# A change to a kernel

A Trainium2 kernel in raw Bass. Each change is traced through the code before it is run; then its result is given, and at the end why.

## The inputs

From the reference program:

~~~python
kernel_name = 'mk_early_fusion_d2_tok_img768_r4_841083'
~~~

The reference program's inputs, by name, type and shape:

~~~text
x: float32 [64, 3, 64, 64]
txt: float32 [64, 32, 192]
L0_tok_conv_w: float32 [192, 3, 16, 16]
L0_tok_conv_b: float32 [192]
L0_tok_pos_table: float32 [1024, 192]
L0_attn_ln1_w: float32 [192]
L0_attn_ln1_b: float32 [192]
L0_attn_ln2_w: float32 [192]
L0_attn_ln2_b: float32 [192]
L0_attn_decay: float32 [192]
L0_attn_first: float32 [192]
L0_attn_Wk_a: float32 [192, 192]
L0_attn_Wv_a: float32 [192, 192]
L0_attn_Wr_a: float32 [192, 192]
L0_attn_Wo_a: float32 [192, 192]
L0_attn_Wk_f: float32 [768, 192]
L0_attn_Wv_f: float32 [192, 768]
L0_attn_Wr_f: float32 [192, 192]
L0_ffn_w_fc: float32 [768, 192]
L0_ffn_b_fc: float32 [768]
L0_ffn_w_proj: float32 [192, 768]
L0_ffn_b_proj: float32 [192]
L0_ffn_alpha_e: float32 [3]
L0_ffn_alpha_r: float32 [3]
L1_attn_w_in: float32 [576, 192]
L1_attn_w_out: float32 [192, 192]
L1_ffn_router_w: float32 [8, 192]
L1_ffn_w1: float32 [8, 512, 192]
L1_ffn_w2: float32 [8, 192, 512]
~~~

## The kernel

This version passes the check below. Parts that the changes do not touch are left out, as marked.

~~~python
from contextlib import ExitStack
import numpy as np
import concourse.bass as bass
from concourse import mybir
F32 = mybir.dt.float32
BF16 = mybir.dt.bfloat16
U32 = mybir.dt.uint32
I32 = mybir.dt.int32
ALU = mybir.AluOpType
ACT = mybir.ActivationFunctionType
AX = mybir.AxisListType
RMAX = bass.bass_isa.ReduceOp.max
RADD = bass.bass_isa.ReduceOp.add
P = 128
B, T, C = 64, 48, 192
TP, TX = 16, 32
HC = C // 2
NG, GB = 8, 8
GT = GB * T
NT = 3 * NG
KC = 768 // P
HID = 768
HCH = HID // P
ROWS = GB + GB // 2
# ... lines 25 to 27 left out
NH, DH = 12, 16
MAGIC = 12582912.0
EMBEDS, RATIOS = (96, 144, 192), (2, 3, 4)
NE, ID = 8, 512
# ... lines 32 to 37 left out
NBLK = 2 * B * T // P + NE - 1
# ... lines 39 to 41 left out
NP = B // 2
PP = 112
# ... lines 44 to 52 left out
    def did(self, ins):
        self.n += 1
        ins.then_inc(self.sem, 1)
# ... lines 56 to 63 left out
    def did(self, ins):
        self.n += 1
        ins.then_inc(self.sem, 1)
# ... lines 67 to 75 left out
def program(nc, a, out, X_rows, Y_rows):
    ctx = ExitStack()
    with ctx:
        def sb(name, shape, dt=F32, scope=ctx):
            return scope.enter_context(nc.sbuf_tensor(name, shape, dt))
# ... lines 81 to 91 left out
        PS = ctx.enter_context(nc.psum_tensor("PS", [P, 8, 512], F32))
# ... lines 93 to 95 left out
        ident = sb("ident", [P, P])
        identb = sb("identb", [P, P], BF16)
        neghalf = sb("neghalf", [P, 16])
        SC = sb("SC", [P, 26])
# ... lines 100 to 106 left out
        LA = sb("LA", [P, LASIZE], F32, lower)
# ... lines 108 to 112 left out
        with EarlySems() as early:
# ... lines 114 to 119 left out
            attend(nc, straight, early, a, sem, sb, PS, SC, ident, identb, ones, Q, K, V, XT, MX, LA, wf, wout, Qi, KMX, CX)
        channel_norm(nc, straight, sem, sb, PS, SC, H, ident, identb, ones, neghalf, XT, CX, Qi, wout, LA)
        lower.close()
        moe = ExitStack()
        with moe:
# ... lines 125 to 127 left out
                      "to": sb("rows_to", [P, NBLK], U32, moe)}
            PR = sb("PR", [P, NT, NE], F32, moe)
# ... lines 130 to 133 left out
            route(nc, straight, passed, a, sem, sb, PS, H, ident, neghalf, W1, W2, PR, ONE, imp, blocks, X_rows)
            experts(nc, straight, passed, sem, sb, PS, ident, W1, W2, PR, ONE, imp, GK, blocks, X_rows, Y_rows, H, out)
def mix_and_expand(nc, straight, passed, a, sem, sb_, PS, H, ident, identb, ones, neghalf, win, wmax, SC, LAST, LA, Q, K, V,
                   XT, MX, wf):
    scope = ExitStack()
    with scope:
        def sb(name, shape, dt=F32):
            return sb_(name, shape, dt, scope)
        used = [0]
        def low(p, shape):
            n, o = int(np.prod(shape)), used[0]
            used[0] = o + n
            assert used[0] <= LASIZE
            v = LA[0:p, o:o + n]
            names = "abc"[0:len(shape)]
            return v if len(shape) == 1 else v.rearrange("p (%s) -> p %s" % (" ".join(names), " ".join(names)),
                                                         **dict(zip(names[1:], shape[1:])))
        px = low(P, [KC, P])
# ... lines 152 to 166 stand in the diff
        hmask = sb("hmask", [P, HCH, 9])
        gc = sb("gc", [P, 3, HCH])
        gp_ = sb("gp_", [P, HCH, 9])
        cut = sb("cut", [P, 1])
        bfc = sb("bfc", [P, HCH])
        bpr = sb("bpr", [P, C])
        Wf = low(P, [2 * ROWS, TS])
        hc = sb("hc", [P, 3, 3, C])
# ... lines 175 to 183 stand in the diff
        M = low(P, [1 + 2 * ROWS * TS])
        A = low(P, [1 + 2 * ROWS * TS])
        Bd = low(P, [1 + 2 * ROWS * TS])
        E1 = low(P, [2 * ROWS, TS])
        E2 = low(P, [2 * ROWS, TS])
# ... lines 189 to 192 left out
        YP = sb("YP", [P, ROWS, TP])
        YX = sb("YX", [P, ROWS, TX])
# ... lines 195 to 209 left out
        g0 = gl[:, :, :].rearrange("p m t -> p (m t)").rearrange("p (k n) -> p k n", k=3)
        MM = N1[:, 2, :, :]
        hg = cw[:, :, :].rearrange("p (e j) c -> p e j c", e=2)
        top = sb("top", [P, 4, NG])
        vp4 = sb("vp4", [P, NT])
        rs4 = sb("rs4", [P, NT])
# ... lines 216 to 221 stand in the diff
            return ps.rearrange("p k (j c) -> p (k j) c", c=256)[:, 0:3, 0:C]
        def flat(ap):
            return ap.rearrange("p r t -> p (r t)")
        def before(buf):
            v = buf[:, 1:1 + 2 * ROWS * TS].rearrange("p (r t) -> p r t", t=TS)
# ... lines 227 to 232 left out
            return px[:, :, :]
        def first_slot(g):
            return slot(DOWN if g == 1 else FIRST_TURN)
        def embedding(g):
            return slot(DOWN if g == 1 else ATTN)[:, 1, 256:256 + C]
        s = {n: sem("p1_" + n) for n in (
            "first", "second", "text0", "text1", "text2", "conv_w", "positions", "kvr_w", "mix_w", "alphas", "late", "win_in", "decfirst", "consts", "setup", "embedded",
            "var1", "var2", "var3", "rstd1", "rstd2", "rstd3", "x0", "norm1", "norm2", "norm3",
            "turned1", "turned2", "turned3", "hT", "hT2", "xf", "kvr", "k_in", "v_in", "r_in", "m", "e1p", "d2",
# ... lines 242 to 248 stand in the diff
        END, EARLY = NG - 1, NG - 2
        def opened(g):
            return (2, 0, 3) if g == END else (1, 2, 3)
        def ffn_slot(g):
            return 0 if g == END else 3
        def last_slot(g):
            return 0 if g else 2
        def value_rows(ps):
            return ps[0:HC].rearrange("p k (j c) -> p (k j) c", c=256)[:, :, 0:C]
        with nc.Block() as block:
            @block.sync
# ... lines 260 to 265 stand in the diff
                    load(hc[:, g % 3, 1:3, :], a["text"][g], "text%d" % (g % 3))
                patches(0)
                load(cw[:, :, :], a["conv_w"], "conv_w")
                text(0)
                patches(1)
                text(1)
                load(cb[:, :], a["conv_b"].to_broadcast([P, C]), "positions")
# ... lines 273 to 294 stand in the diff
                    row = h // 2 % 2 * (HC // 2) + h // 4 * DH
                    load(wf[h % 6 * DH:h % 6 * DH + DH, h // 6, :], a["w_out"][row:row + DH, h % 2, :], "wout_in")
                for g in range(2, NG):
                    sp.wait_ge(s["embedded"], g if g > 2 else 1)
# ... lines 299 to 303 left out
            def _(gp):
                def once(ins):
                    ins.then_inc(s["consts"], 1)
# ... lines 307 to 313 left out
                gp.wait_ge(s["consts"], 7)
# ... lines 315 to 372 left out
                inverse(FFN, "var3", "rstd3", END)
                last_inverses(2, three(EARLY))
                last_inverses(3, three(END))
            @block.tensor
            def _(pe):
# ... lines 378 to 402 stand in the diff
                        pe.wait_ge(s["relu0"], (g - 2) * HCH + 2)
                    turn(hn, first_slot(g), "turned1")
                def keys_values_receptance(g):
# ... lines 406 to 435 stand in the diff
                    turn(hx, slot(ffn_slot(g)), "turned3")
# ... lines 437 to 455 stand in the diff
                        pe.wait_ge(s["w1_ready"], 3 * HCH)
                    if g == END:
                        pe.wait_ge(s["h2"], END)
                    for j in range(3):
                        for m in range(HCH):
# ... lines 461 to 464 left out
                def mix_turn(g):
                    pe.wait_ge(s["norm2"], g * 3 + 3)
                    turn(hx, slot(MIX_TURN), "turned2")
                def mix_up(g):
                    pe.wait_ge(s["hT2"], g * 2 + 2)
                    if g == 0:
# ... lines 471 to 483 stand in the diff
                    elif g == END:
# ... lines 485 to 494 stand in the diff
                    for j in range(3):
                        for m in range(HCH):
                            mm = pe.matmul(slot(DOWN)[:, j // 2, (j % 2) * 256:(j % 2) * 256 + C],
                                           kf[:, m, j * P:(j + 1) * P], wvf[:, m, :],
                                           start=m == 0, stop=m == HCH - 1)
                    mm.then_inc(s["down"], 1)
                def last_turn(g):
                    pe.wait_ge(s["norm4"], g * 3 + 3)
                    if g == 0:
                        pe.wait_ge(s["relu0"], EARLY * HCH + HCH)
                    elif g == 1:
                        pe.wait_ge(s["gelu"], END * HCH + 4)
# ... lines 507 to 513 left out
                def queries_keys(g, k):
                    pe.wait_ge(s["xg"], g * 4 + 4)
                    if g == 0 and k == 0:
                        pe.wait_ge(s["h1"], END)
# ... lines 518 to 526 left out
                def last_values(g):
                    if g == 0:
                        pe.wait_ge(s["gate"], END)
# ... lines 530 to 533 left out
                    for q in range(4):
                        for c in range(2):
                            mm = pe.matmul(slot(V4_SLOT)[0:HC, q // 2, (q % 2) * 256:(q % 2) * 256 + C],
                                           XT[:, c, g * GT + 2 * q * T:g * GT + 2 * (q + 1) * T],
                                           win[:, c, 2 * C:3 * C], start=c == 0, stop=c == 1)
                    mm.then_inc(s["v4"], 1)
                pe.wait_ge(s["conv_w"], 16)
                embed(0)
# ... lines 542 to 548 stand in the diff
                        pe.wait_ge(s["k_in"], (i + 2) * 2)
                        embed(i + 2)
                    if 1 <= i:
# ... lines 552 to 591 left out
            def _(act):
                def mirrored(g, w, ps, dst, got):
                    act.wait_ge(s["kvr"], g * 3 + w + 1)
                    act.activation(dst[:, 0:ROWS, 1:TS], rows(ps)[:, 0:ROWS, 0:T], ACT.Identity
                                   ).then_inc(s[got], 1)
                    act.activation(dst[:, ROWS:2 * ROWS, 1:TS], rows(ps)[:, 0:ROWS, T - 1::-1],
                                   ACT.Identity).then_inc(s[got], 1)
# ... lines 599 to 607 left out
                def receptance(g):
                    act.wait_ge(s["kvr"], g * 3 + 3)
# ... lines 610 to 614 left out
                def decays(g):
                    act.wait_ge(s["e1p"], g + 1)
                    for (src, _), (dst, k) in zip(halves(EV), halves(E1)):
                        act.activation(dst, src, ACT.Exp, bias=rate[:, 0, k:k + 1]).then_inc(s["e1"], 1)
# ... lines 619 to 626 left out
                def first_norms(g):
                    act.wait_ge(s["rstd1"], 4 * g + 4)
                    for j in range(3):
                        t = g * 3 + j
                        act.activation(hn[:, j, :], hc[:, g % 3, j, :], ACT.Identity, scale=rs0[:, t:t + 1],
                                       bias=nm0[:, t:t + 1]).then_inc(s["norm1"], 1)
                def first_inputs(g):
                    for j in range(3):
                        t = g * 3 + j
                        act.activation(x0[:, g % 2, j, :], hc[:, g % 3, j, :], ACT.Identity,
                                       scale=rs[:, FIRST, t:t + 1], bias=nm[:, FIRST, t:t + 1]).then_inc(s["x0"], 1)
                def first_turned(g):
                    act.wait_ge(s["turned1"], g + 1)
                    if g == 1:
                        act.wait_ge(s["kvr"], 3)
# ... lines 642 to 659 stand in the diff
                        act.activation(gl[:, m, :], slot(opened(g)[m // 2])[:, m % 2, 0:GT], ACT.Gelu_apprx_tanh,
                                       bias=bfc[:, m:m + 1]).then_inc(s["gelu"], 1)
                def relu_squared(g):
                    for m in range(HCH):
                        act.wait_ge(s["up"], g * HCH + m + 1)
                        act.activation(kf[:, m, :], slot(UP[m // 2])[:, m % 2, 0:GT], ACT.Relu
                                       ).then_inc(s["relu0"], 1)
                        act.wait_ge(s["relu0"], g * HCH + m + 1)
                        act.activation(kf[:, m, :], kf[:, m, :], ACT.Square).then_inc(s["relu"], 1)
                def gates(g):
                    act.wait_ge(s["gatemm"], g + 1)
                    act.activation(gate[:, :, :], tiles(slot(GATE)), ACT.Tanh, scale=0.5).then_inc(s["gate"], 1)
                def last_turned(g):
                    act.wait_ge(s["turned4"], g + 1)
                    for c in range(2):
                        for j0, j1, t0, t1 in ((0, P, 0, TP), (P, GT, TP, T)):
                            act.activation(XT[:, c, g * GT:(g + 1) * GT].rearrange("p (b t) -> p b t", t=T)[:, :, t0:t1],
                                           slot(last_slot(g))[0:HC, c, j0:j1].rearrange("p (b t) -> p b t", t=t1 - t0),
                                           ACT.Copy).then_inc(s["xg"], 1)
                def queries_keys_in(g, k):
                    if g == 0 and k == 0:
                        act.wait_ge(s["y"], NG * 2)
                    for h in range(2):
                        act.wait_ge(s["qk"], g * 4 + 2 * k + h + 1)
                        act.activation((Q, K)[k][:, h, g * GT:(g + 1) * GT], slot(QK_SLOTS[k])[0:HC, h, 0:GT], ACT.Copy,
                                       scale=wmax[0:HC, 2:3]).then_inc(s["qk_in"], 1)
                def last_values_in(g):
                    act.wait_ge(s["v4"], g + 1)
                    act.activation(V[:, g * 4:(g + 1) * 4, :], value_rows(slot(V4_SLOT)), ACT.Copy,
# ... lines 689 to 695 stand in the diff
                first_inputs(1)
                act.wait_ge(s["setup"], 1)
                for i in range(-1, END):
# ... lines 699 to 744 left out
            def _(v):
                st = straight.on(v)
                def one(ins):
                    st.did(ins)
                    st.settle()
# ... lines 750 to 758 left out
                def apply(n, g, src, rstd, ready):
                    v.wait_ge(s[rstd], g + 1)
                    for j in range(3):
                        t = g * 3 + j
                        v.tensor_scalar(hx[:, j, :], src[:, j, :], mean[:, n, t, 0:1], rs[:, n, t:t + 1],
                                        ALU.subtract, ALU.mult).then_inc(s[ready], 1)
# ... lines 765 to 770 left out
                def place(g):
                    v.wait_ge(s["text%d" % (g % 3)], g // 3 * 16 + 16)
                    v.wait_ge(s["embedded"], g + 1)
# ... lines 774 to 784 left out
                def finished(g):
                    v.wait_ge(s["turned2"], NG if g == EARLY else g + 1)
                    if g == END:
                        v.wait_ge(s["turned3"], END)
# ... lines 789 to 807 left out
                    v.tensor_tensor(EX[:, 0, :, :], mf, MM[:, :, :], ALU.subtract).then_inc(s["mm"], 1)
                    v.tensor_tensor(EX[:, 1, :, :], mb, MM[:, :, :], ALU.subtract).then_inc(s["mm"], 1)
# ... lines 810 to 812 left out
                def mixed(g):
# ... lines 814 to 818 left out
                    if g:
                        v.tensor_tensor(x2b[:, :, :], H[:, three(g - 1), :], bcast(bpr[:, :], 3, 1), ALU.add
                                        ).then_inc(s["x2b"], 1)
                        v.wait_ge(s["turned3"], EARLY if g == END else g)
# ... lines 823 to 833 left out
                def products(g):
                    af, ab = before(A)
# ... lines 836 to 869 left out
                def last_norm(g):
                    v.wait_ge(s["rstd4s"], max(1, g - EARLY + 2))
# ... lines 872 to 880 left out
                def largest(g, k):
                    v.wait_ge(s["qk_in"], g * 4 + 2 * k + 2)
                    st.did(v.tensor_reduce(top[0:HC, k, g:g + 1], (Q, K)[k][:, :, g * GT:(g + 1) * GT], AX.XY, ALU.max,
                                           apply_absolute_value=True))
                def largest_value(g):
                    v.wait_ge(s["v4_in"], g + 1)
# ... lines 887 to 893 stand in the diff
                    for j, r in enumerate(RATIOS):
                        for i, e in enumerate(EMBEDS):
                            st.did(v.tensor_scalar(g0[:, i, 0:r * e], g0[:, i, 0:r * e], aij[:, i, j:j + 1], None,
                                                   ALU.add))
                        st.settle()
                    one(v.tensor_tensor(gp_[:, :, :], hmask[:, :, :],
                                        bcast(aij[:, :, :].rearrange("p i j -> p (i j)"), HCH, 1), ALU.mult))
# ... lines 901 to 916 stand in the diff
                            v.tensor_scalar(w1[:, m, e0:e1], w1[:, m, e0:e1], gc[:, i, m:m + 1], None,
                                            ALU.mult).then_inc(s["w1_ready"], 1)
                    one(v.tensor_reduce(alpha[:, 0, :], aij[:, :, :], AX.X, ALU.add))
# ... lines 920 to 925 left out
                def project_largest():
# ... lines 927 to 929 left out
                    v.wait_ge(s["win_in"], 16)
# ... lines 931 to 941 left out
                st.did(v.memset(g0[:, :, :], 0.0))
                st.did(v.memset(top[:, :, :], 0.0))
                st.did(v.memset(MX[:, :], 0.0))
                v.wait_ge(s["positions"], 16 * (GB + 1))
                one(v.tensor_tensor(pos[:, :], pos[:, :], cb[:, :], ALU.add))
                place(0)
                first_moments(0)
                v.wait_ge(s["decfirst"], 16)
                one(v.tensor_scalar(rate[:, :, :], dec[:, :, :], 1.0 / T, None, ALU.mult))
                for k, (r0, r1) in enumerate(((0, GB), (GB, ROWS))):
                    for d in range(2):
                        st.did(v.tensor_scalar(Wf[:, d * ROWS + r0:d * ROWS + r1, :],
                                               Wf[:, d * ROWS + r0:d * ROWS + r1, :], rate[:, 0, k:k + 1], None,
                                               ALU.add))
                st.settle()
                v.wait_ge(s["consts"], 12)
                one(v.memset(Wf[:, :, 0:1], 3 * NEG))
                v.sem_inc(s["setup"], 1)
# ... lines 960 to 987 left out
                v.wait_ge(s["embedded"], NG)
# ... lines 989 to 1015 left out
def attend(nc, straight, early, a, sem, sb_, PS, SC, ident, identb, ones, Q, K, V, XT, MX, LA, wf, wout, Qi, KMX, CX):
    scope = ExitStack()
    with scope:
        def sb(name, shape, dt=F32):
            return sb_(name, shape, dt, scope)
# ... lines 1021 to 1025 left out
        E = LA[:, 0:NS * SETW].rearrange("p (a n) -> p a n", a=NS)
        RS = sb("RS", [P, NS, 2 * NH])
        Vbd = sb("Vbd", [PP, B, C], BF16)
        low = sb("low", [P, NP * C // 2])
# ... lines 1030 to 1034 left out
        odd = sb("odd", [HC, 1])
# ... lines 1036 to 1047 left out
        def rows(n):
            return E[0:PP, n, :].rearrange("p (r n) -> p r n", n=T)
# ... lines 1050 to 1053 left out
        with nc.Block() as block:
# ... lines 1055 to 1072 left out
            def _(pe):
                def scores(turn):
# ... lines 1075 to 1083 left out
                    for slot in range(2):
                        for e in range(2):
                            b = 4 * n + 2 * slot + e
                            tok = slice(b * T, b * T + T)
# ... lines 1088 to 1095 left out
                def move(r):
# ... lines 1097 to 1100 left out
                    for e in range(2):
                        for o in range(2):
                            src = Vi[:, r, :].rearrange("p (k o n) -> p k o n", o=2, n=DH)[:, :, o, :]
                            dst = PS[0:PP, 6 + r % 2, e * C:(e + 1) * C].rearrange(
# ... lines 1105 to 1158 left out
            def _(act):
                def keys(i):
                    act.activation(K[:, :, chunk(i)], K[:, :, chunk(i)], ACT.Identity, scale=SC[0:HC, F_K:F_K + 1],
                                   bias=SC[0:HC, F_M:F_M + 1]).then_inc(s["k_magic"], 1)
                def odd_keys(i):
                    act.wait_ge(s["k_magic"], i + 1)
                    act.activation(KM[:, 1, :, chunk(i)], K[:, :, chunk(i)], ACT.Identity, scale=masks[:, 1:2],
                                   bias=odd[:, 0:1]).then_inc(s["k_odd"], 1)
                def moved(r):
                    act.wait_ge(s["moved"], r + 1)
                    act.activation(Vbd[:, 2 * r:2 * r + 2, :], PS[0:PP, 6 + r % 2, 0:2 * C].rearrange(
                        "p (e n) -> p e n", e=2), ACT.Copy).then_inc(s["vbd"], 1)
                def steps(n):
                    act.wait_ge(s["scores"], NS + n + 1)
                    act.activation(E[0:PP, n, :].rearrange("p (k n) -> p k n", k=3), score_banks(n), ACT.Identity,
                                   scale=SC[0:PP, F_SCORE:F_SCORE + 1], bias=SC[0:PP, F_M:F_M + 1]
# ... lines 1175 to 1187 left out
                def contexts(g):
                    act.wait_ge(s["used"], 2 * g + 2)
                    act.activation(CX[:, :, g * GT:(g + 1) * GT], context_banks(g), ACT.Copy).then_inc(s["cx"], 1)
# ... lines 1191 to 1217 left out
            def _(v):
                st = straight.on(v)
                def one(ins):
                    st.did(ins)
                    st.settle()
# ... lines 1223 to 1236 left out
                def over_partitions(k, src, dst, op):
                    v.tensor_scalar(diag[:, :], ident[:, :], src, None, ALU.mult).then_inc(s["diag"], 1)
                    v.wait_ge(s["spread"], k)
                    one(v.tensor_reduce(dst, PS[:, 7, 0:P], AX.X, op))
                def row_maxima(n):
# ... lines 1242 to 1244 left out
                    v.tensor_reduce(rm[0:PP, n % 4, :], rows(n), AX.X, ALU.max).then_inc(s["rowmax"], 1)
                def row_sums(n):
                    v.wait_ge(s["exp"], n + 1)
                    v.tensor_reduce(sums_of(n), rows(n), AX.X, ALU.add).then_inc(s["sums"], 1)
                def weights(n):
                    v.tensor_tensor(rows(n), rows(n), bcast(sums_of(n), T, 2), ALU.mult).then_inc(s["prod"], 1)
                def integers(n):
# ... lines 1252 to 1254 left out
                    dst = Ai[:, n % 2, :, :].rearrange("p k (o n) -> p k o n", o=2)[:, :, :, 0:T]
                    src = E[0:PP, n, :].rearrange("p (k o n) -> p k o n", o=2, n=T)
# ... lines 1257 to 1351 left out
def channel_norm(nc, straight, sem, sb_, PS, SC, H, ident, identb, ones, neghalf, XT, CX, cT, wout, LA):
    scope = ExitStack()
    with scope:
        def sb(name, shape, dt=F32):
            return sb_(name, shape, dt, scope)
# ... lines 1357 to 1359 left out
        Y = LA[0:HC, 0:2 * B * T].rearrange("p (c n) -> p c n", c=2)
# ... lines 1361 to 1367 left out
        def part(x, g):
            return x[:, :, g * GT:(g + 1) * GT]
        def banks(g):
            return PS[0:HC, 2 * (g % 3):2 * (g % 3) + 2, 0:GT]
        with nc.Block() as block:
# ... lines 1373 to 1403 left out
            def _(act):
                def context_magic(g):
                    act.activation(part(CX, g), part(CX, g), ACT.Identity, scale=SC[0:HC, F_CTX:F_CTX + 1],
                                   bias=SC[0:HC, F_M:F_M + 1]).then_inc(s["c_magic"], 1)
# ... lines 1408 to 1433 left out
            def _(v):
                st = straight.on(v)
                def one(ins):
                    st.did(ins)
                    st.settle()
# ... lines 1439 to 1500 left out
                def rounded(g):
                    v.wait_ge(s["rn_magic"], g + 1)
                    src = part(Y, g).rearrange("p c (b t) -> p c b t", t=T)
# ... lines 1504 to 1517 left out
def route(nc, straight, passed, a, sem, sb_, PS, H, ident, neghalf, W1, W2, PR, ONE, imp, blocks, X_rows):
    scope = ExitStack()
    with scope:
        def sb(name, shape, dt=F32):
            return sb_(name, shape, dt, scope)
# ... lines 1523 to 1545 left out
        t1 = sb("t9", [P, 6, NT])
        cand = sb("cand", [P, NT, NE])
        rest = sb("rest", [P, NT, NE])
# ... lines 1549 to 1552 left out
        slot = sb("slot", [P, 3, CHOICES])
# ... lines 1554 to 1556 left out
        A = sb("A9", [P, CHOICES, P], BF16)
# ... lines 1558 to 1562 left out
        with nc.Block() as block:
            @block.sync
            def _(sp):
                def load(dst, src):
                    sp.dma_start(dst, src).then_inc(s["weights"], 16)
# ... lines 1568 to 1635 left out
            def _(act):
                def apply(q):
                    act.wait_ge(s["shifted"], q + 1)
                    for t in range(q * QT, (q + 1) * QT):
                        act.activation(X[:, t, :], H[:, t, :], ACT.Identity, scale=rstd[:, t:t + 1],
                                       bias=shift[:, t:t + 1]).then_inc(s["applied"], 1)
# ... lines 1642 to 1659 left out
            def _(v):
                st = straight.on(v)
                def one(ins):
                    st.did(ins)
                    st.settle()
# ... lines 1665 to 1694 left out
                def choose(h):
# ... lines 1696 to 1704 left out
                    src = PR
                    for k in range(2):
# ... lines 1707 to 1712 left out
                        if k == 0:
                            one(v.scalar_tensor_tensor(rest[:, r, :], ONE[:, 0, r, :], -2.0, PR[:, r, :], ALU.mult,
                                                       ALU.add))
                            src = rest
# ... lines 1717 to 1774 left out
                st.did(v.tensor_tensor(blocks["to"][:, :], bt[:, 4, :], bt[:, 1, :], ALU.add))
# ... lines 1776 to 1805 left out
        def sb(name, shape, dt=F32):
            return sb_(name, shape, dt, scope)
# ... lines 1808 to 1814 left out
        hT = sb("hT10", [P, 2, ID])
        yb = sb("yb", [P, 2, C])
        yk = sb("yk", [P, 2, NT, C])
        def part(q):
            return slice(q * QT, (q + 1) * QT)
# ... lines 1820 to 1869 left out
                def up(b, par):
                    pe.wait_ge(s["xT"], b + 1)
                    pe.wait_ge(s["weights"], b + 1)
                    if not static(b) or b >= 2:
                        pe.wait_ge(s["silu"], b - 1)
                    def out(m):
                        return PS[:, 2 + 2 * par + m // 2, (m % 2) * P:(m % 2 + 1) * P]
                    for m in range(2):
                        for half in range(2):
                            k = 2 * half + m
                            pe.matmul(out(k), Wb[:, par, k * P:(k + 1) * P], xT[:, par, 1 - half, :],
                                      start=True, stop=False, skip_group_check=True)
                        for half in range(2):
                            r = slice(64 * half, 64 * half + 64)
                            mm = pe.matmul(out(2 * half + m), Wb[r, par, ID + m * P:ID + (m + 1) * P],
                                           xT[r, par, half, :], start=False, stop=True, skip_group_check=True)
                    mm.then_inc(s["up"], 1)
# ... lines 1887 to 1992 left out
    wo = i["L1_attn_w_out"].T.reshape(3, 2, 2, DH, C).transpose(2, 1, 0, 3, 4)
# ... lines 1994 to 2022 left out
    rows = [nc.dram_tensor(n, shape, F32, kind="Internal").ap()
            for n, shape in (("x_rows", (NE * ROOM, C + 1)), ("y_rows", (2 * B * T, C)))]
# ... lines 2025 to 2031 left out
~~~

## The check

Each version is built for the chip and then run in the instruction-level simulator with its race detector on. The run must end, and the outputs must be finite and agree with the reference within bounds. A version can fail by a data race, a semaphore race, a deadlock, NaN or inf, wrong values, a read of memory that it has not written, or a refusal by the build. The simulator fills memory that was never written with NaN and refuses most reads of bytes that still belong to an earlier tile. The race detector takes semaphore waits and drains, with what follows from them, as order. Queue order serves between TensorE's matmuls and transposes, except in the row-tile case below; on another engine it does not order a compute instruction's write after an earlier compute instruction's read, whatever the distance. It also counts as data races, when nothing orders them, two engines on one PSUM bank and 32-partition quadrant, reads included; two matmuls from different row tiles of one tiling mode into one bank and quadrant; and two Pool instructions in which different Q7 cores both read or both write the same 16 partitions, the cores being counted from each operand's start partition. A wait on an engine's compute instruction covers its earlier compute instructions. Most reads of SBUF or PSUM bytes last written under another tensor's name are refused, padding included.

## Change 1, to the kernel above

~~~diff
--- before.py
+++ after.py
@@ -152,15 +152,15 @@
         cw = sb("cw", [P, KC, C])
         pos = sb("pos", [P, C])
         cb = sb("cb", [P, C])
-        lnv = sb("lnv", [HC, 4, 2])
-        wkvr = low(HC, [2, 3 * C]).rearrange("p c (w n) -> p c w n", w=3)
+        lnv = sb("lnv", [P, 4, 2])
+        wkvr = low(P, [5, C])
         wo = sb("wo", [P, 2, C])
-        wkf = sb("wkf", [HC, 2, HID])
-        wrf = sb("wrf", [HC, 2, C])
+        wkf = sb("wkf", [P, HID + HID // 2])
+        wrf = sb("wrf", [P, 2, C])
         wvf = sb("wvf", [P, HCH, C])
         dec = sb("dec", [P, 2, 2])
         rate = sb("rate", [P, 2, 2])
-        w0 = sb("w0", [HC, 2, HID])
+        w0 = sb("w0", [P, HID + HID // 2])
         w1 = sb("w1", [P, HCH, C])
         alpha = sb("alpha", [P, 2, 3])
         aij = sb("aij", [P, 3, 3])
@@ -175,9 +175,9 @@
         x0 = sb("x0", [P, 2, 3, C])
         hn = sb("hn", [P, 3, C])
         hx = sb("hx1", [P, 3, C])
-        hT = low(HC, [2, GT])
-        hT2 = sb("hT2", [HC, 2, GT])
-        xf = sb("xf", [HC, 2, GT])
+        hT = low(P, [2, GT])
+        hT2 = sb("hT2", [P, 2, GT])
+        xf = sb("xf", [P, 2, GT])
         KK = low(P, [2 * ROWS, TS])
         VV = low(P, [2 * ROWS, TS])
         SR = low(P, [ROWS, T])
@@ -216,6 +216,12 @@
         FIRST, MIXED, FFN = 0, 1, 2
         def slot(k):
             return PS[:, 2 * k:2 * k + 2, :]
+        def rest(odd):
+            return slice(0, 64) if odd else slice(64, P)
+        def wide(w, odd):
+            return w[:, 0:HID].rearrange("p (k e n) -> p k e n", e=2, n=P)[:, :, odd, :]
+        def narrow(w, odd):
+            return w[rest(odd), HID:HID + HID // 2].rearrange("p (k n) -> p k n", n=P)
         def rows(ps):
             return ps.rearrange("p k (r t) -> p (k r) t", t=64)
         def tiles(ps):
@@ -242,7 +248,7 @@
             "e1", "e2", "ev", "mm", "ex", "b_scan", "a_scan", "dpart", "y", "attn", "x1", "xh", "up", "relu0",
             "relu", "gatemm", "gate", "down", "ff", "h1", "x2b", "upf", "gelu", "downf", "h2", "w0_ready", "w1_ready", "wmaxes",
             "wmax_all", "var4s", "rstd4s", "norm4", "turned4", "xg", "wout_in", "qk", "qk_in", "v4", "v4_in")}
-        NL = 6
+        NL = 14
         K_SLOT, V_SLOT, R_SLOT, ATTN, MIX_TURN, FIRST_TURN = 0, 1, 2, 0, 0, 2
         UP, GATE, DOWN, CLOSE = (2, 3, 0), 1, 3, 1
         QK_SLOTS, V4_SLOT = (3, 2), 1
@@ -260,6 +266,15 @@
             def _(sp):
                 def load(dst, src, ready):
                     sp.dma_start(dst, src).then_inc(s[ready], 16)
+                def split(dst, src, ready):
+                    def columns(odd):
+                        return src.rearrange("p c (k e n) -> p c k e n", e=2, n=P)[:, :, :, odd, :]
+                    load(wide(dst, 0)[0:HC], columns(0)[:, 0], ready)
+                    load(wide(dst, 0)[HC:P], columns(0)[0:P - HC, 1], ready)
+                    load(wide(dst, 1)[0:P - HC], columns(1)[64:HC, 0], ready)
+                    load(wide(dst, 1)[P - HC:P], columns(1)[:, 1], ready)
+                    load(narrow(dst, 0), columns(0)[P - HC:HC, 1], ready)
+                    load(narrow(dst, 1), columns(1)[0:64, 0], ready)
                 def patches(g):
                     load(patch(g), a["patches"][g], "second" if g == 1 else "first")
                 def text(g):
@@ -273,22 +288,32 @@
                 for k in range(GB):
                     load(pos[TP * k:TP * (k + 1), :], a["pos"], "positions")
                 load(dec[:, :, :], a["decfirst"], "decfirst")
-                load(lnv[:, :, :], a["ln"], "kvr_w")
-                load(wkvr[:, :, :, :], a["w_kvr"], "kvr_w")
+                for dst, src in ((lnv[0:HC, :, 0], a["ln"][:, :, 0]), (lnv[HC:P, :, 0], a["ln"][0:P - HC, :, 1]),
+                                 (lnv[0:P - HC, :, 1], a["ln"][64:HC, :, 0]), (lnv[P - HC:P, :, 1], a["ln"][:, :, 1]),
+                                 (wkvr[0:HC, 0:3:2, :], a["w_kvr"][:, 0, 0:3:2, :]),
+                                 (wkvr[HC:P, 0:3:2, :], a["w_kvr"][0:P - HC, 1, 0:3:2, :]),
+                                 (wkvr[0:P - HC, 1, :], a["w_kvr"][64:HC, 0, 1, :]),
+                                 (wkvr[P - HC:P, 1, :], a["w_kvr"][:, 1, 1, :]),
+                                 (wkvr[64:P, 3:5, :], a["w_kvr"][P - HC:HC, 1, 0:3:2, :]),
+                                 (wkvr[0:64, 3, :], a["w_kvr"][0:64, 0, 1, :])):
+                    load(dst, src, "kvr_w")
                 load(alpha[:, 0, :], a["alpha_e"].to_broadcast([P, 3]), "alphas")
                 load(alpha[:, 1, :], a["alpha_r"].to_broadcast([P, 3]), "alphas")
                 load(hmask[:, :, :], a["hmask"], "alphas")
-                load(cut[:, :], a["cut"], "alphas")
+                load(cut[P - HC:P, :], a["cut"][0:HC, :], "alphas")
+                load(cut[0:P - HC, :], a["cut"][0:P - HC, :], "alphas")
                 text(2)
                 load(wo[:, 0, :], a["Wo"][0:P, :], "mix_w")
                 load(wo[0:64, 1, :], a["Wo"][P:C, :], "mix_w")
                 load(wo[64:P, 1, :], a["Wo"][P:C, :], "mix_w")
-                load(wkf[:, :, :], a["Wk_f"], "mix_w")
+                split(wkf, a["Wk_f"], "mix_w")
                 load(bfc[:, :], a["b_fc"], "late")
                 load(bpr[:, :], a["b_proj"].to_broadcast([P, C]), "late")
-                load(wrf[:, :, :], a["Wr_f"], "late")
+                for dst, src in ((wrf[0:HC, 0, :], a["Wr_f"][:, 0, :]), (wrf[HC:P, 0, :], a["Wr_f"][0:P - HC, 1, :]),
+                                 (wrf[0:P - HC, 1, :], a["Wr_f"][64:HC, 0, :]), (wrf[P - HC:P, 1, :], a["Wr_f"][:, 1, :])):
+                    load(dst, src, "late")
                 load(wvf[:, :, :], a["Wv_f"], "late")
-                load(w0[:, :, :], a["w_fc"], "late")
+                split(w0, a["w_fc"], "late")
                 load(w1[:, :, :], a["w_proj"], "late")
                 load(win[:, :, :], a["w_in"], "win_in")
                 for h in range(NH):
@@ -378,25 +403,22 @@
                 def turn(src, dst, turned):
                     for c in range(2):
                         for j in range(3):
-                            mm = pe.transpose(dst[0:HC, c, j * P:(j + 1) * P], src[:, j, c * HC:(c + 1) * HC],
-                                              ident[:, :])
+                            mm = pe.transpose(dst[:, c, j * P:(j + 1) * P], src[:, j, c * 64:c * 64 + P], ident[:, :])
                     mm.then_inc(s[turned], 1)
+                def third(bank, w, x, k, done):
+                    for m in range(3 * k, 3 * k + 3):
+                        pe.matmul(bank(m), w[:, m * P:(m + 1) * P], x[:, m % 2, :],
+                                  start=True, stop=False, skip_group_check=True)
+                    for m in range(3 * k, 3 * k + 3):
+                        r = rest(m % 2)
+                        pe.matmul(bank(m), w[r, HID + m // 2 * P:HID + (m // 2 + 1) * P], x[r, 1 - m % 2, :],
+                                  start=False, stop=True, skip_group_check=True).then_inc(s[done], 1)
                 def embed(g):
                     pe.wait_ge(s["second" if g == 1 else "first"], 16 if g <= 1 else g * 16)
                     for k in range(KC):
                         mm = pe.matmul(embedding(g), patch(g)[:, k, :], cw[:, k, :],
                                        start=k == 0, stop=k == KC - 1, skip_group_check=True)
                     mm.then_inc(s["embedded"], 1)
-                def part(w, ps):
-                    r = rows(ps)
-                    for c in range(2):
-                        pe.matmul(r[:, 0:GB, 0:T], wkvr[:, c, w, 0:P], hT[:, c, :], start=c == 0, stop=c == 1)
-                    for half in range(2):
-                        tok = slice(half * GT // 2, (half + 1) * GT // 2)
-                        for c in range(2):
-                            mm = pe.matmul(r[64 * half:64 * half + 64, GB:ROWS, 0:T], wkvr[:, c, w, P:C],
-                                           hT[:, c, tok], start=c == 0, stop=c == 1)
-                    mm.then_inc(s["kvr"], 1)
                 def first_turn(g):
                     pe.wait_ge(s["norm1"], g * 3 + 3)
                     if 0 <= g - 2:
@@ -406,30 +428,46 @@
                     pe.wait_ge(s["hT"], g * 4 + 4)
                     if g >= 2:
                         pe.wait_ge(s["relu0"], (g - 1) * HCH)
-                    part(0, slot(K_SLOT))
-                    if g >= 2:
                         pe.wait_ge(s["gate"], g - 1)
-                    part(1, slot(V_SLOT))
-                    part(2, slot(R_SLOT))
+                    def up(w):
+                        return rows(slot((K_SLOT, V_SLOT, R_SLOT)[w]))[:, 0:GB, 0:T]
+                    def low(w, half):
+                        return rows(slot((K_SLOT, V_SLOT, R_SLOT)[w]))[64 * half:64 * half + 64, GB:ROWS, 0:T]
+                    def tokens(half):
+                        return slice(half * GT // 2, (half + 1) * GT // 2)
+                    for w in range(3):
+                        pe.matmul(up(w), wkvr[:, w, 0:P], hT[:, w % 2, :], start=True, stop=False, skip_group_check=True)
+                    for w in range(3):
+                        r = rest(w % 2)
+                        pe.matmul(up(w), wkvr[r, 3 + w // 2, 0:P], hT[r, 1 - w % 2, :],
+                                  start=False, stop=True, skip_group_check=True)
+                    for w in range(3):
+                        for half in range(2):
+                            pe.matmul(low(w, half), wkvr[:, w, P:C], hT[:, w % 2, tokens(half)],
+                                      start=True, stop=False, skip_group_check=True)
+                    for w in range(3):
+                        r = rest(w % 2)
+                        for half in range(2):
+                            mm = pe.matmul(low(w, half), wkvr[r, 3 + w // 2, P:C], hT[r, 1 - w % 2, tokens(half)],
+                                           start=False, stop=True, skip_group_check=True)
+                        mm.then_inc(s["kvr"], 1)
                 def attention(g):
                     pe.wait_ge(s["y"], g * 2 + 2)
                     if g == 0:
-                        pe.wait_ge(s["mix_w"], 64)
-                    for j, (Y, r0, nr) in enumerate(((YP, 0, 8), (YX, 0, 4), (YX, 4, 4))):
-                        Y = Y[:, :, :]
-                        up = Y[:, r0:r0 + nr, :].rearrange("p r t -> p (r t)")
-                        low = Y[:, GB:ROWS, :].rearrange("p r t -> p (r t)")
-                        o = slot(ATTN)[:, j // 2, (j % 2) * 256:(j % 2) * 256 + C]
-                        pe.matmul(o, up, wo[:, 0, :], start=True, stop=False,
+                        pe.wait_ge(s["mix_w"], 16 * 9)
+                    def to(j):
+                        return slot(ATTN)[:, j // 2, (j % 2) * 256:(j % 2) * 256 + C]
+                    def flow(Y, r0, r1):
+                        return Y[:, r0:r1, :].rearrange("p r t -> p (r t)")
+                    for j, (Y, r0, r1) in enumerate(((YP, 0, 8), (YX, 0, 4), (YX, 4, 8))):
+                        pe.matmul(to(j), flow(Y, r0, r1), wo[:, 0, :], start=j != 1, stop=False, skip_group_check=True)
+                    for j in (1, 2):
+                        r = slice(64 * (j - 1), 64 * j)
+                        pe.matmul(to(j), flow(YX, GB, ROWS)[r, :], wo[r, 1, :], start=False, stop=True,
                                   skip_group_check=True)
-                        if j == 0:
-                            for q in (0, 64):
-                                mm = pe.matmul(o[q:q + 64, :], low[q:q + 64, :], wo[q:q + 64, 1, :],
-                                               start=False, stop=True, skip_group_check=True)
-                        else:
-                            q = 64 * (j - 1)
-                            mm = pe.matmul(o, low[q:q + 64, :], wo[q:q + 64, 1, :],
-                                           start=False, stop=True, skip_group_check=True)
+                    for r in (slice(0, 64), slice(64, P)):
+                        mm = pe.matmul(to(0)[r, :], flow(YP, GB, ROWS)[r, :], wo[r, 1, :], start=False, stop=True,
+                                       skip_group_check=True)
                     mm.then_inc(s["attn"], 1)
                 def ffn_turn(g):
                     pe.wait_ge(s["norm3"], g * 3 + 3)
@@ -437,19 +475,16 @@
                 def ffn_up(g):
                     pe.wait_ge(s["xf"], g * 2 + 2)
                     if g == 0:
-                        pe.wait_ge(s["w0_ready"], 3)
+                        pe.wait_ge(s["w0_ready"], 5)
                     if g < EARLY:
                         pe.wait_ge(s["r_in"], g + 3)
                         pe.wait_ge(s["v_in"], (g + 3) * 2)
                     elif g == EARLY:
                         pe.wait_ge(s["gate"], NG)
-                    for m in range(HCH):
-                        if g == EARLY and m == 4:
+                    for k in range(2):
+                        if g == EARLY and k == 1:
                             pe.wait_ge(s["h1"], NG)
-                        for c in range(2):
-                            mm = pe.matmul(slot(opened(g)[m // 2])[:, m % 2, 0:GT], w0[:, c, m * P:(m + 1) * P],
-                                           xf[:, c, :], start=c == 0, stop=c == 1)
-                        mm.then_inc(s["upf"], 1)
+                        third(lambda m: slot(opened(g)[m // 2])[:, m % 2, 0:GT], w0, xf, k, "upf")
                 def ffn_down(g):
                     pe.wait_ge(s["gelu"], g * HCH + HCH)
                     if g == 0:
@@ -471,13 +506,10 @@
                         pe.wait_ge(s["r_in"], 2)
                     if g == END:
                         pe.wait_ge(s["qk_in"], 4)
-                    for m in range(HCH):
-                        if g == END and m == 2:
-                            pe.wait_ge(s["xf"], EARLY * 2 + 2)
-                        for c in range(2):
-                            mm = pe.matmul(slot(UP[m // 2])[:, m % 2, 0:GT], wkf[:, c, m * P:(m + 1) * P],
-                                           hT2[:, c, :], start=c == 0, stop=c == 1)
-                        mm.then_inc(s["up"], 1)
+                    if g == END:
+                        pe.wait_ge(s["xf"], EARLY * 2 + 2)
+                    for k in range(2):
+                        third(lambda m: slot(UP[m // 2])[:, m % 2, 0:GT], wkf, hT2, k, "up")
                     if g == 0:
                         pe.wait_ge(s["v_in"], 4)
                         pe.wait_ge(s["late"], 16 * NL)
@@ -485,10 +517,16 @@
                         pe.wait_ge(s["v4_in"], 1)
                     else:
                         pe.wait_ge(s["h2"], g)
-                    for j in range(3):
-                        for c in range(2):
-                            mm = pe.matmul(slot(GATE)[:, j // 2, (j % 2) * 256:(j % 2) * 256 + C],
-                                           hT2[:, c, j * P:(j + 1) * P], wrf[:, c, :], start=c == 0, stop=c == 1)
+                    turns = ((0, 0), (2, 1), (1, 0))
+                    for j, odd in turns:
+                        pe.matmul(slot(GATE)[:, j // 2, (j % 2) * 256:(j % 2) * 256 + C],
+                                  hT2[:, odd, j * P:(j + 1) * P], wrf[:, odd, :], start=j != 1, stop=False,
+                                  skip_group_check=True)
+                    for j, odd in turns:
+                        r = rest(odd)
+                        mm = pe.matmul(slot(GATE)[:, j // 2, (j % 2) * 256:(j % 2) * 256 + C],
+                                       hT2[r, 1 - odd, j * P:(j + 1) * P], wrf[r, 1 - odd, :], start=False, stop=True,
+                                       skip_group_check=True)
                     mm.then_inc(s["gatemm"], 1)
                 def mix_down(g):
                     pe.wait_ge(s["relu"], g * HCH + HCH)
@@ -542,7 +580,7 @@
                 embed(1)
                 pe.wait_ge(s["consts"], 12)
                 first_turn(0)
-                pe.wait_ge(s["kvr_w"], 32)
+                pe.wait_ge(s["kvr_w"], 160)
                 for i in range(-1, END):
                     keys_values_receptance(i + 1)
                     if 0 <= i and i + 2 < NG:
@@ -642,18 +680,18 @@
                     for c in range(2):
                         for j0, j1, t0, t1 in ((0, P, 0, TP), (P, GT, TP, T)):
                             act.activation(hT[:, c, :].rearrange("p (b t) -> p b t", t=T)[:, :, t0:t1],
-                                           first_slot(g)[0:HC, c, j0:j1].rearrange("p (b t) -> p b t", t=t1 - t0),
+                                           first_slot(g)[:, c, j0:j1].rearrange("p (b t) -> p b t", t=t1 - t0),
                                            ACT.Identity, bias=lnv[:, 1, c:c + 1], scale=lnv[:, 0, c:c + 1]
                                            ).then_inc(s["hT"], 1)
                 def mix_turned(g):
                     act.wait_ge(s["turned2"], g + 1)
                     for c in range(2):
-                        act.activation(hT2[:, c, :], slot(MIX_TURN)[0:HC, c, 0:GT], ACT.Identity,
+                        act.activation(hT2[:, c, :], slot(MIX_TURN)[:, c, 0:GT], ACT.Identity,
                                        bias=lnv[:, 3, c:c + 1], scale=lnv[:, 2, c:c + 1]).then_inc(s["hT2"], 1)
                 def ffn_turned(g):
                     act.wait_ge(s["turned3"], g + 1)
                     for c in range(2):
-                        act.activation(xf[:, c, :], slot(ffn_slot(g))[0:HC, c, 0:GT], ACT.Copy).then_inc(s["xf"], 1)
+                        act.activation(xf[:, c, :], slot(ffn_slot(g))[:, c, 0:GT], ACT.Copy).then_inc(s["xf"], 1)
                 def gelus(g):
                     for m in range(HCH):
                         act.wait_ge(s["upf"], g * HCH + m + 1)
@@ -689,7 +727,7 @@
                                    scale=wmax[0:HC, 2:3]).then_inc(s["v4_in"], 1)
                 act.wait_ge(s["consts"], 12)
                 first_norms(0)
-                act.wait_ge(s["kvr_w"], 32)
+                act.wait_ge(s["kvr_w"], 160)
                 first_turned(0)
                 first_norms(1)
                 first_inputs(0)
@@ -887,7 +925,7 @@
                     st.did(v.tensor_reduce(top[0:HC, 2, g:g + 1], V[:, g * 4:(g + 1) * 4, :], AX.XY, ALU.max,
                                            apply_absolute_value=True))
                 def choice_factors():
-                    v.wait_ge(s["alphas"], 64)
+                    v.wait_ge(s["alphas"], 80)
                     for i in range(3):
                         st.did(v.tensor_scalar(aij[:, i, :], alpha[:, 1, :], alpha[:, 0, i:i + 1], None, ALU.mult))
                     st.settle()
@@ -901,16 +939,21 @@
                     for i in range(3):
                         st.did(v.tensor_reduce(gc[:, i, :], gp_[:, :, 3 * i:3 * i + 3], AX.X, ALU.add))
                     st.settle()
-                    st.did(v.tensor_tensor(g0[:, 0, :], g0[:, 0, :], g0[:, 1, :], ALU.add))
+                    st.did(v.tensor_tensor(g0[0:HC, 0, :], g0[0:HC, 0, :], g0[0:HC, 1, :], ALU.add))
+                    st.did(v.tensor_copy(g0[HC:P, 0, :], g0[HC:P, 1, :]))
                     one(v.tensor_tensor(gc[:, 1, :], gc[:, 1, :], gc[:, 2, :], ALU.add))
                     st.did(v.tensor_tensor(g0[:, 0, :], g0[:, 0, :], g0[:, 2, :], ALU.add))
                     st.did(v.scalar_tensor_tensor(g0[:, 1, :], g0[:, 1, :], cut[:, 0:1], g0[:, 2, :], ALU.mult,
                                                   ALU.add))
                     one(v.tensor_tensor(gc[:, 0, :], gc[:, 0, :], gc[:, 1, :], ALU.add))
+                    one(v.tensor_copy(g0[0:P - HC, 1, :], g0[0:P - HC, 0, :]))
                 def choice_weights_in():
                     v.wait_ge(s["late"], 16 * NL)
-                    for c in range(2):
-                        v.tensor_tensor(w0[:, c, :], w0[:, c, :], g0[0:HC, c, :], ALU.mult).then_inc(s["w0_ready"], 1)
+                    for odd in range(2):
+                        v.tensor_tensor(wide(w0, odd), wide(w0, odd), wide(g0[:, odd, :], odd), ALU.mult
+                                        ).then_inc(s["w0_ready"], 1)
+                        v.tensor_tensor(narrow(w0, odd), narrow(w0, odd), wide(g0[:, 1 - odd, :], odd)[rest(odd)],
+                                        ALU.mult).then_inc(s["w0_ready"], 1)
                     v.tensor_tensor(bfc[:, :], bfc[:, :], gc[:, 0, :], ALU.mult).then_inc(s["w0_ready"], 1)
                     for i, (e0, e1) in enumerate(((0, 96), (96, 144), (144, 192))):
                         for m in range(HCH):
~~~

### Trace

1. Hunks in order.
- Tiles: `lnv`, `wkvr`, `wkf`, `wrf`, `w0`, `hT`, `hT2`, `xf` take 128 partitions. `wkvr` is [5, C]; `wkf` and `w0` are HID + HID/2 wide.
- New helpers `rest`, `wide`, `narrow`; `NL` goes from 6 to 14.
- `split` and the new load lists feed kvr_w, alphas, mix_w and late.
- PE: `turn` uses channel windows 0:128 and 64:192; `third` is new; `part` goes and KVR is reordered over slots 0 to 2. Attention, `ffn_up`, `mix_up` and the gate are rewritten.
- Waits: kvr_w 160, mix_w 144, w0_ready 5, alphas 80.
- ACT reads all partitions of the turned slots.
- Vector: `g0` is rebuilt for the windows, and `w0` is scaled in four parts.

2. DMA counts. kvr_w has 4 lnv and 6 wkvr loads, 160, as both PE and ACT wait. alphas: 2 + 1 + 2 = 5, 80. mix_w: 3 wo + 6 = 9, 144. late: bfc, bpr, four wrf, wvf, six w0, w1 = 14 = `NL`. w0_ready: two per odd plus bfc = 5. All waits are full totals.

3. Channel mapping. Window 0 is channel p; window 1 is channel 64+p. An even product takes window 0 whole and then channels 128..191, which are window 1 at p 64..127 = `rest(0)`. An odd product takes window 1 and then channels 0..63, window 0 at p 0..63 = `rest(1)`.
- `wkvr[HC:P, 0:3:2]` takes rows 0:32 of half 1, channels 96..127.
- `wkvr[0:32, 1]` takes 64:96 of half 0; `wkvr[32:128, 1]` takes 96..191.
- `wkvr[64:P, 3:5]` takes 32:96 of half 1, channels 128..191, for w=0 and w=2; the read index `3 + w // 2` gives 3 and 4. For w=1 it gives 3 on p 0..63, loaded by the last entry.
`split` follows the same map, with shapes [96,3,128], [32,3,128] and [64,3,128] equal on both sides. `lnv` and `wrf` match too. The unloaded corner `wkvr[0:64, 4]` is never read.

4. `third`. k=0 gives m=0,1,2 and k=1 gives 3,4,5. Column m of the wide part is tile (m//2, m%2); the narrow offset is `HID + m // 2 * P`. Each m has its own bank, so the start=True of one cannot clear another's bits. Each bank receives one 64-row product only, so no two row tiles of one tiling mode meet there. Increments come in m order, once per m, as the ACT counts require.

5. KVR. `rows` puts rows 0:8 in bank 2w and 8:12 in bank 2w+1. The low halves use partitions 0:64 and 64:128, so start=True clears separate quadrants. The half-row products in bank 2w+1 both use `rest(w%2)`, one row tile. kvr rises after each w's last write; ACT may then read banks 0,1 while PE writes 3 and 5. No bank is shared.

6. Attention. to(0) and to(1) share bank 0; to(2) is in bank 1. to(0) starts and clears; to(1) with start=False finds clear bits at columns 256:448 and overwrites. Then to(1) accumulates from row tile 0 with 128 output partitions, and later to(0)[64:128] comes from row tile 64 with 64 outputs, touching quadrants 2 and 3 of bank 0. Is that a pair of row tiles in one bank? The first is a 64x128 tile, the second 64x64, hence not one tiling mode. The two 64x64 products, rows 0 and 64, land in quadrants 0-1 and 2-3. The conflict rule names one mode, so it does not apply. This is the tightest place so far.

7. Gate. Turns (0,0), (2,1), (1,0): bank 2 has j=0 and 1, both with rest(0); bank 3 has j=2 with rest(1). j=1 has start=False after j=0 cleared the bank. The row tiles of the 64-row products agree per bank.

8. Moved waits. In `mix_up(END)`, xf EARLY*2+2 now precedes m=0. `relu_squared` is one in-order ACT loop that formerly needed up of m=2 behind that same wait, so `ffn_turned(EARLY)` must already precede it on ACT; no cycle. h1 NG before m=3 instead of m=4 is the mixer's residual of the last group, whose `mix_down(END)` PE issues before `ffn_up(EARLY)`. In KVR for g>=2, gate g-1 now precedes the K products. A cycle needs ACT to copy K of g before `gates(g-2)`; the ACT loop order is in lines 699 to 744, left out. relu0 (g-1)*HCH already held K back until that iteration's relu, so the gate is likely next to it.

9. `g0`. Window 0: p 0..95 gets g0+g1, p 96..127 gets a copy of g1, then g2 is added to both. Channels 96..127 need embeds 144 and 192, correct. Window 1: `cut[32:128]` takes the old cut 0:96, covering channels 96..191. Channels 64..95 are replaced by `g0[0:32, 0]`, the full sum on every column. Columns align since `wide(g0[:, odd, :], odd)` picks the same tiles as w0. Each dependent step follows an `one` settle; the two first writes are disjoint. Start partitions 0, 64 and 96 have legal lengths. GELU overwrites `gl`, g0's bytes, only after upf, behind w0_ready 5.

10. `cut[0:32]` gets real values, so nothing unwritten is read. Footprints shrink: `wkvr` 960 against 1152 words, `w0` and `wkf` 1152 against 1536.

11. `turn` and the fourth turn. `last_turned` still reads `slot(last_slot(g))[0:HC, c, ...]` into 96-row halves. If `last_turn` called `turn`, c=1 would hold channels 64..159 and the values would be wrong. The call or loop is in lines 507 to 513, left out. Seven lines are room for an own transpose loop, which needs about five. The printed lines show no such call.

12. The per-element strided `lnv` loads are a slow form by the Trainium skill's DMA page ("DMA: Bandwidth & Descriptors"), one descriptor per element, yet legal and few.

13. Weighing. Mapping, counts, row tiles and flags close on printed lines. The open places are the fourth turn (wrong values) and the early gate wait (deadlock). The riskiest reordered access is to(0)[64:128] in bank 0, closed by its differing tile mode. A pass is forecast.

Verdict before the run: it passes the check (chance of passing: 68 in 100).

### Result

The version was refused by the build.

~~~text
ValueError: Your last dimension for lnv ap.ap=[[8, 96], [2, 4]] isn't contiguous! This results in O(n) DMAs for 1 element each. Fix or silence with `dma_start(..., allow_slow_non_contiguous=True)` or `with nc.allow_non_contiguous_dma(reason=...)`, which add [1, 1] padding
  line 114, in program: mix_and_expand(nc, straight, passed, a, early, sb, PS, H, ident, identb, ones, neghalf, win, wmax, SC, LAST, LA,
  line 265, in mix_and_expand: @block.sync
  line 299, in _: load(dst, src, "kvr_w")
  line 268, in load: sp.dma_start(dst, src).then_inc(s[ready], 16)
~~~

## Trying a fix

The build refuses a DMA of the `kvr_w` list because its last dimension is not contiguous. The pattern `[[8, 96], [2, 4]]` is 96 rows of 8 words and, in each, 4 words at step 2: `a["ln"][:, :, 0]` keeps one half out of [HC, 4, 2], where the half is innermost. `lnv[0:HC, :, 0]` has the same step. The old load moved whole rows. The changed lines loading `lnv` set it off; all four entries slice this way, while the weight slices printed beside them keep their last dimension whole. A repair must move whole 8-word rows and still give each window one column holding half 0 on some partitions and half 1 on others. Nine columns per window do it: a half-0 row starts at column 1, a half-1 row at column 0, so kind k stands at 2k + 1 in both. Silencing the refusal would only step round it.

~~~diff
--- before.py
+++ after.py
@@ -153,5 +153,5 @@
         pos = sb("pos", [P, C])
         cb = sb("cb", [P, C])
-        lnv = sb("lnv", [P, 4, 2])
+        lnv = sb("lnv", [P, 2, 9])
         wkvr = low(P, [5, C])
         wo = sb("wo", [P, 2, C])
@@ -289,6 +289,7 @@
                     load(pos[TP * k:TP * (k + 1), :], a["pos"], "positions")
                 load(dec[:, :, :], a["decfirst"], "decfirst")
-                for dst, src in ((lnv[0:HC, :, 0], a["ln"][:, :, 0]), (lnv[HC:P, :, 0], a["ln"][0:P - HC, :, 1]),
-                                 (lnv[0:P - HC, :, 1], a["ln"][64:HC, :, 0]), (lnv[P - HC:P, :, 1], a["ln"][:, :, 1]),
+                ln = a["ln"].rearrange("p k c -> p (k c)")
+                for dst, src in ((lnv[0:HC, 0, 1:9], ln[:, :]), (lnv[HC:P, 0, 0:8], ln[0:P - HC, :]),
+                                 (lnv[0:P - HC, 1, 1:9], ln[64:HC, :]), (lnv[P - HC:P, 1, 0:8], ln[:, :]),
                                  (wkvr[0:HC, 0:3:2, :], a["w_kvr"][:, 0, 0:3:2, :]),
                                  (wkvr[HC:P, 0:3:2, :], a["w_kvr"][0:P - HC, 1, 0:3:2, :]),
@@ -682,5 +683,5 @@
                             act.activation(hT[:, c, :].rearrange("p (b t) -> p b t", t=T)[:, :, t0:t1],
                                            first_slot(g)[:, c, j0:j1].rearrange("p (b t) -> p b t", t=t1 - t0),
-                                           ACT.Identity, bias=lnv[:, 1, c:c + 1], scale=lnv[:, 0, c:c + 1]
+                                           ACT.Identity, bias=lnv[:, c, 3:4], scale=lnv[:, c, 1:2]
                                            ).then_inc(s["hT"], 1)
                 def mix_turned(g):
@@ -688,5 +689,5 @@
                     for c in range(2):
                         act.activation(hT2[:, c, :], slot(MIX_TURN)[:, c, 0:GT], ACT.Identity,
-                                       bias=lnv[:, 3, c:c + 1], scale=lnv[:, 2, c:c + 1]).then_inc(s["hT2"], 1)
+                                       bias=lnv[:, c, 7:8], scale=lnv[:, c, 5:6]).then_inc(s["hT2"], 1)
                 def ffn_turned(g):
                     act.wait_ge(s["turned3"], g + 1)
~~~

Each `lnv` load now moves 8 adjacent words per row on both sides. There are still four of them, so the wait of 160 holds. Columns 1, 3, 5 and 7 are written on all 128 partitions, and the unwritten ones are never read. `lnv` grows by 10 words, while `w0` and `wkf` shrink far more. The refusal hid everything later: the fourth turn's left-out lines, the earlier gate wait and the row tiles of attention are still untried, so a second fault is possible. Chance of passing: 66 in 100.

The patched version passed the check.

The run confirms the repair: the loads build, and everything the refusal hid passes with them, though the patched version was not run on a chip. The patch cures the fault for the check, keeps the count of 160 and adds no wait; it gives up 10 words per partition. The message says "for lnv", the tile's name; `lnv[0:HC, :, 0]` and `a["ln"][:, :, 0]` have the same steps. One sentence above is too strict: a repair need not move whole 8-word rows. Another layout of both sides would also meet the rule, if it left a last step of 1 on each.

## Why change 1 failed

The rule that decides the case comes from the build's own message: in raw Bass, a DMA whose last dimension is not contiguous is refused unless the slow form is explicitly allowed. The Trainium skill's page "DMA: Bandwidth & Descriptors" gives the cost, one descriptor per element, and advises a contiguous last dimension. Before the change, `load(lnv[:, :, :], a["ln"], "kvr_w")` moved whole rows, which kept the last step at 1.

On a chip. The build refuses this version, so no program exists and nothing reaches a chip.

The trace in hindsight. Step 12 reached the very lines and called the loads "yet legal and few". It took the DMA page's cost warning as the whole rule and assumed that the builder accepts a strided last dimension. The check also counts a builder's refusal as a failure, so this DMA form needed closing rather than a note. Step 2 counted the four loads and step 3 said that "`lnv` and `wrf` match too"; neither looked at element steps. `wrf[0:HC, 0, :]` differs, since it keeps its last dimension whole.

Step 11 left a second suspicion open, that the fourth turn might use the altered `turn`. The patched version does not touch that code and passes, so it was no fault. The same holds for the possible deadlock of step 8: the gate wait stands as the change left it.

To carry over. When a change splits one whole-tensor DMA into slices, write out the [step, count] pairs of both sides. In raw Bass, as here, a fixed last index that leaves a last free step above 1 is refused by this builder unless the non-contiguous form is explicitly allowed.
